# Edge stage: the gate's SiLU kept in PSUM in place of an SBUF copy, with the per-step order of tensor, scalar and vector work rearranged

A Trainium2 kernel in raw Bass, reviewed for correctness before it was run.

## The reference

~~~python
import numpy as np
import jax
import jax.numpy as jnp
def _softmax(x, axis=-1):
    return jax.nn.softmax(x, axis=axis)
def _gelu(x):
    return jax.nn.gelu(x, approximate=True)
def _silu(x):
    return jax.nn.silu(x)
def _sigmoid(x):
    return jax.nn.sigmoid(x)
def _layernorm(x, axis=-1, eps=1e-05):
    m = jnp.mean(x, axis=axis, keepdims=True)
    v = jnp.var(x, axis=axis, keepdims=True)
    return (x - m) / jnp.sqrt(v + eps)
def _scatter_add(tgt, idx, src, axis=0):
    return tgt.at[idx].add(src)
def _segment_sum(src, seg, n):
    return jax.ops.segment_sum(src, seg, n)
kernel_name = 'mk_gnn_resnorm_d2_gnn_r8_eefc10'
def setup_inputs(seed: int=0):
    np.random.seed(seed)
    _w = jnp.asarray
    def _rec_inputs():
        import jax
        import jax.numpy as jnp
        _gk = jax.random.key(seed)
        x = -0.0003713 + 1 * jax.random.normal(jax.random.fold_in(_gk, 1), (6250, 256), jnp.float32)
        src = jax.random.randint(jax.random.fold_in(_gk, 2), (200000,), 0, 6250, jnp.int32)
        dst = jnp.minimum((6250 * jax.random.uniform(jax.random.fold_in(_gk, 3), (200000,)) ** 2.0).astype(jnp.int32), 49999)
        _o = jnp.argsort(dst, stable=True)
        src = src[_o]
        dst = dst[_o]
        edge_attr_64 = 0.000151818 + 1.00006 * jax.random.normal(jax.random.fold_in(_gk, 11), (200000, 64), jnp.float32)
        edge_weight = jax.random.uniform(jax.random.fold_in(_gk, 13), (200000,), jnp.float32, 0.0, 4.99999)
        return (x, src, dst, edge_attr_64, edge_weight)
    x, src, dst, edge_attr_64, edge_weight = _rec_inputs()
    def _L0_gnn_setup():
        import jax, jax.numpy as jnp
        import numpy as np
        N, IN_CH, HEADS, OUT_CH, E = (6250, 256, 4, 64, 100000)
        key = jax.random.key(seed)
        k1, k2, k3, k4, k5 = jax.random.split(key, 5)
        x = jax.random.normal(k1, (N, IN_CH), dtype=jnp.float32)
        edge_index = jax.random.randint(k2, (2, E), 0, N, dtype=jnp.int64)
        bw = float(np.sqrt(6.0 / (IN_CH + HEADS * OUT_CH)))
        ba = float(np.sqrt(6.0 / (HEADS + OUT_CH)))
        weight = jax.random.uniform(k3, (IN_CH, HEADS * OUT_CH), jnp.float32, -bw, bw)
        attn_l = jax.random.uniform(k4, (HEADS, OUT_CH), jnp.float32, -ba, ba)
        attn_r = jax.random.uniform(k5, (HEADS, OUT_CH), jnp.float32, -ba, ba)
        return {'x': x, 'edge_index': edge_index, 'weight': weight, 'attn_l': attn_l, 'attn_r': attn_r}
    _L0_gnn_all = _L0_gnn_setup()
    _L0_gnn_in = {k: v for k, v in _L0_gnn_all.items() if k in ('weight', 'attn_l', 'attn_r')}
    del _L0_gnn_all
    def _L1_gnn_setup():
        import jax, jax.numpy as jnp
        import numpy as np
        H = 256
        R = 64
        N = 2500
        E = 40000
        CUTOFF_LO = 0.0
        CUTOFF_UP = 5.0
        LN_EPS = 1e-05
        def _layernorm(x, g, b):
            mu = jnp.mean(x, axis=-1, keepdims=True)
            var = jnp.var(x, axis=-1, keepdims=True)
            return (x - mu) * jax.lax.rsqrt(var + LN_EPS) * g + b
        def _cosine_cutoff(r):
            c = 0.5 * (jnp.cos(r * (jnp.pi / CUTOFF_UP)) + 1.0)
            return c * (r < CUTOFF_UP).astype(r.dtype)
        key = jax.random.key(seed)
        ks = jax.random.split(key, 16)
        def xavier(k, shape):
            fan_in, fan_out = (shape[1], shape[0])
            lim = np.sqrt(6.0 / (fan_in + fan_out))
            return jax.random.uniform(k, shape, jnp.float32, -lim, lim)
        x = jax.random.normal(ks[0], (N, H), jnp.float32)
        edge_index = jax.random.randint(ks[1], (2, E), 0, N, jnp.int64)
        edge_weight = jax.random.uniform(ks[2], (E,), jnp.float32, 0.0, CUTOFF_UP)
        edge_attr = jax.random.normal(ks[3], (E, R), jnp.float32)
        return {'x': x, 'edge_index': edge_index, 'edge_weight': edge_weight, 'edge_attr': edge_attr, 'ln_g': jnp.ones((H,), jnp.float32), 'ln_b': jnp.zeros((H,), jnp.float32), 'Wq': xavier(ks[4], (H, H)), 'bq': jnp.zeros((H,), jnp.float32), 'Wk': xavier(ks[5], (H, H)), 'bk': jnp.zeros((H,), jnp.float32), 'Wv': xavier(ks[6], (H, H)), 'bv': jnp.zeros((H,), jnp.float32), 'Wo': xavier(ks[7], (H, H)), 'bo': jnp.zeros((H,), jnp.float32), 'Wdk': xavier(ks[8], (H, R)), 'bdk': jnp.zeros((H,), jnp.float32), 'Wdv': xavier(ks[9], (H, R)), 'bdv': jnp.zeros((H,), jnp.float32)}
    _L1_gnn_all = _L1_gnn_setup()
    _L1_gnn_in = {k: v for k, v in _L1_gnn_all.items() if k in ('ln_g', 'ln_b', 'Wq', 'bq', 'Wk', 'bk', 'Wv', 'bv', 'Wo', 'bo', 'Wdk', 'bdk', 'Wdv', 'bdv')}
    del _L1_gnn_all
    return {'x': x, 'src': src, 'dst': dst, 'edge_attr_64': edge_attr_64, 'edge_weight': edge_weight, 'L0_gnn_weight': _L0_gnn_in['weight'], 'L0_gnn_attn_l': _L0_gnn_in['attn_l'], 'L0_gnn_attn_r': _L0_gnn_in['attn_r'], 'L1_gnn_ln_g': _L1_gnn_in['ln_g'], 'L1_gnn_ln_b': _L1_gnn_in['ln_b'], 'L1_gnn_Wq': _L1_gnn_in['Wq'], 'L1_gnn_bq': _L1_gnn_in['bq'], 'L1_gnn_Wk': _L1_gnn_in['Wk'], 'L1_gnn_bk': _L1_gnn_in['bk'], 'L1_gnn_Wv': _L1_gnn_in['Wv'], 'L1_gnn_bv': _L1_gnn_in['bv'], 'L1_gnn_Wo': _L1_gnn_in['Wo'], 'L1_gnn_bo': _L1_gnn_in['bo'], 'L1_gnn_Wdk': _L1_gnn_in['Wdk'], 'L1_gnn_bdk': _L1_gnn_in['bdk'], 'L1_gnn_Wdv': _L1_gnn_in['Wdv'], 'L1_gnn_bdv': _L1_gnn_in['bdv']}
def reference(x, src, dst, edge_attr_64, edge_weight, L0_gnn_weight, L0_gnn_attn_l, L0_gnn_attn_r, L1_gnn_ln_g, L1_gnn_ln_b, L1_gnn_Wq, L1_gnn_bq, L1_gnn_Wk, L1_gnn_bk, L1_gnn_Wv, L1_gnn_bv, L1_gnn_Wo, L1_gnn_bo, L1_gnn_Wdk, L1_gnn_bdk, L1_gnn_Wdv, L1_gnn_bdv):
    import jax
    import jax.numpy as jnp
    def _L0_gnn_ref(x, edge_index, weight, attn_l, attn_r):
        import jax, jax.numpy as jnp
        import numpy as np
        N, IN_CH, HEADS, OUT_CH, E = (6250, 256, 4, 64, 100000)
        heads, out_ch = attn_l.shape
        n = x.shape[0]
        xt = jnp.matmul(x, weight).reshape(-1, heads, out_ch)
        row, col = (edge_index[0], edge_index[1])
        alpha_l = jnp.einsum('ehd,hd->eh', xt[row], attn_l)
        alpha_r = jnp.einsum('ehd,hd->eh', xt[col], attn_r)
        alpha = jax.nn.softmax(jax.nn.leaky_relu(alpha_l + alpha_r, 0.01), axis=1)
        tmp = jnp.einsum('nh,nhd->nd', alpha[:n], xt[col[:n]])
        out = jnp.broadcast_to(tmp[:, None, :], (n, heads, out_ch))
        return out.reshape(n, heads * out_ch)
    def _L1_gnn_ref(x, edge_index, edge_weight, edge_attr, ln_g, ln_b, Wq, bq, Wk, bk, Wv, bv, Wo, bo, Wdk, bdk, Wdv, bdv):
        import jax, jax.numpy as jnp
        import numpy as np
        H = 256
        R = 64
        N = 2500
        E = 40000
        CUTOFF_LO = 0.0
        CUTOFF_UP = 5.0
        LN_EPS = 1e-05
        def _layernorm(x, g, b):
            mu = jnp.mean(x, axis=-1, keepdims=True)
            var = jnp.var(x, axis=-1, keepdims=True)
            return (x - mu) * jax.lax.rsqrt(var + LN_EPS) * g + b
        def _cosine_cutoff(r):
            c = 0.5 * (jnp.cos(r * (jnp.pi / CUTOFF_UP)) + 1.0)
            return c * (r < CUTOFF_UP).astype(r.dtype)
        src = edge_index[0]
        dst = edge_index[1]
        x_norm = _layernorm(x, ln_g, ln_b)
        q = x_norm @ Wq.T + bq
        k = x_norm @ Wk.T + bk
        v = x_norm @ Wv.T + bv
        dk = jax.nn.silu(edge_attr @ Wdk.T + bdk)
        dv = jax.nn.silu(edge_attr @ Wdv.T + bdv)
        q_i = q[dst]
        k_j = k[src]
        v_j = v[src]
        attn = jnp.sum(q_i * k_j * dk, axis=1)
        attn = jax.nn.silu(attn) * _cosine_cutoff(edge_weight)
        msg = v_j * dv * attn[:, None]
        agg = jax.ops.segment_sum(msg, dst, num_segments=x.shape[0])
        out = agg @ Wo.T + bo
        return x + out
    edge_index = jnp.stack([src, dst])
    x = _layernorm(x + _L0_gnn_ref(x, edge_index, L0_gnn_weight, L0_gnn_attn_l, L0_gnn_attn_r), axis=-1)
    x = _layernorm(x + _L1_gnn_ref(x, edge_index, edge_weight, edge_attr_64, L1_gnn_ln_g, L1_gnn_ln_b, L1_gnn_Wq, L1_gnn_bq, L1_gnn_Wk, L1_gnn_bk, L1_gnn_Wv, L1_gnn_bv, L1_gnn_Wo, L1_gnn_bo, L1_gnn_Wdk, L1_gnn_bdk, L1_gnn_Wdv, L1_gnn_bdv), axis=-1)
    return x
_drawn_inputs = setup_inputs
def setup_inputs(seed=0):
    import zlib
    import numpy as np
    out = dict(_drawn_inputs(seed))
    spreads = {'L1_gnn_ln_g': (1.0, 0.2),
     'L1_gnn_ln_b': (0.0, 0.1),
     'L1_gnn_bq': (0.0, 0.1),
     'L1_gnn_bk': (0.0, 0.1),
     'L1_gnn_bv': (0.0, 0.1),
     'L1_gnn_bo': (0.0, 0.396),
     'L1_gnn_bdk': (0.0, 0.1),
     'L1_gnn_bdv': (0.0, 0.1)}
    factors = {}
    for name, (base, spread) in spreads.items():
        noise = np.random.default_rng([zlib.crc32(name.encode()), seed]).standard_normal(out[name].shape)
        drawn = base * np.exp(spread * noise) if base else spread * noise
        out[name] = jnp.asarray(drawn.astype(out[name].dtype))
    for name, factor in factors.items():
        out[name] = (out[name] * factor).astype(out[name].dtype)
    return out
~~~

## The kernel before

This version passed the check below.

Parts that the change does not touch are left out, as marked.

~~~python
import math
from contextlib import ExitStack
import concourse.bass as bass
from concourse import mybir
P = 128
F32 = mybir.dt.float32
F32R = mybir.dt.float32r
BF16 = mybir.dt.bfloat16
I32 = mybir.dt.int32
U32 = mybir.dt.uint32
ALU = mybir.AluOpType
ACT = mybir.ActivationFunctionType
AX = mybir.AxisListType
EPS = 1e-5
BIASED = 20
SLOPE = 0.01
CUTOFF = 5.0
H = 256
HEADS = 4
DH = H // HEADS
R = 64
LOT = 10
GROUP = 4
SPAN = P * GROUP
BLOCK_TILES = 16
BLOCK = P * BLOCK_TILES
def gnn_kernel(nc, x, x_turned, src_tiles, dst_tiles, edge_weight_tiles, src_first, dst_first, attr_groups, n_edges,
               weight, attn_l, attn_r, ln_g, ln_b, wqkv_t, bqkv, wo_t, bo, wd_t, bd, out):
    N = x.shape[0]
    BLOCKS = src_tiles.shape[1] // BLOCK_TILES
    TILES = -(-N // P)
    NP = (TILES + 1) * P
    FULL, REST = N // P, N % P
    TAB = H + 2 * HEADS
    SPARE_TILES, SPARE_ROWS = divmod(BLOCKS * BLOCK - n_edges, P)
    assert SPARE_TILES <= BLOCKS
    xt_tab = nc.dram_tensor("xt_tab", (TILES * P, TAB), F32, kind="Internal").ap()
    left_tab = nc.dram_tensor("left_tab", (TILES * P, HEADS), F32, kind="Internal").ap()
    q_tab = nc.dram_tensor("q_tab", (NP, 2 * H), F32, kind="Internal").ap()
    kv_tab = nc.dram_tensor("kv_tab", (TILES * P, 2 * H), F32, kind="Internal").ap()
    sum_tab = nc.dram_tensor("sum_tab", (NP, H), F32, kind="Internal").ap()
    with ExitStack() as top:
        def keep(name, shape, dt):
            return top.enter_context(nc.sbuf_tensor(name, shape, dt))
# ... lines 45 to 66 left out
        hot_t = keep("hot_t", [P, 2, GROUP, P], F32R)
        weighed_hot = keep("weighed_hot", [P, 2, GROUP, P], F32)
        with nc.cleanup_on_exit(), ExitStack() as ctx:
            def sb(name, shape, dt):
                return ctx.enter_context(nc.sbuf_tensor(name, shape, dt))
            def psum(name, shape, dt):
                return ctx.enter_context(nc.psum_tensor(name, shape, dt))
            def sem(name):
                return nc.alloc_semaphore(name=name)
# ... lines 76 to 78 left out
            SLOTS = 6
# ... lines 80 to 118 left out
            PAIRS = range(0, TILES, 2)
            LOTS = LOT // 2
            stored = [sem(f"stored{j}") for j in range(LOTS)]
            projected, projected_copied = sem("projected"), sem("projected_copied")
            with nc.Block() as block:
# ... lines 124 to 186 left out
                def _(act):
                    nc.scalar.preload_act_table(ACT.Sin)
                    def copy_projected(t):
                        act.wait_ge(projected, t + 1)
                        if t >= LOT:
                            act.wait_ge(stored[t % LOT // 2], 32 * (t // LOT))
                        nc.scalar.copy(xt_out[:, t % LOT, :], xt_ps[:, t % SLOTS, 0:TAB]).then_inc(projected_copied, 1)
                    def round_weights():
                        act.wait_ge(wd_landed, 64)
                        nc.scalar.copy(wd_hi_lo[:], wd_raw[:]).then_inc(wd_rounded, 1)
                        nc.scalar.copy(wd_bias[0:R, :], wd_raw[0:R, :]).then_inc(wd_rounded, 1)
                        nc.scalar.copy(wd_bias[R:P, :], bd_raw[R:P, :]).then_inc(wd_rounded, 1)
                    def sine():
                        act.wait_ge(angle_ready, 1)
# ... lines 201 to 230 left out
                def _(dve):
# ... lines 232 to 252 left out
                    nc.vector.tensor_copy(b_wide[:], ln_apart[:].unsqueeze(2).broadcast_to([P, 2, P])).then_inc(b_ready, 1)
                    for t in (hot, weighed_hot):
                        nc.vector.memset(t[:], 0.0)
                    for t in (high, hot_t, q_win):
# ... lines 257 to 311 left out
        edge_stage(nc, dict(
            ident_bf=ident_bf, iota=iota, steps=steps, src_tiles=src_tiles, dst_f=dst_f, cut=cut, window_f=window_f, walk=walk, total=total,
            wd_hi_lo=wd_hi_lo, wd_bias=wd_bias, q_tab=q_tab, kv_tab=kv_tab, sum_tab=sum_tab, attr_groups=attr_groups,
            high=high, low=low, q_win=q_win, hot=hot, hot_t=hot_t, weighed_hot=weighed_hot, NP=NP, N=N, BLOCKS=BLOCKS))
        output_stage(nc, dict(
            x_sb=x_sb, ident=ident, wo=wo, bo_half=bo_half, sum_tab=sum_tab, out=out, N=N))
class Scope:
    def __init__(self, nc, ctx, prefix):
        self.nc, self.ctx, self.prefix = nc, ctx, prefix
    def sb(self, name, shape, dt):
        return self.ctx.enter_context(self.nc.sbuf_tensor(self.prefix + name, shape, dt))
    def psum(self, name, shape, dt):
        return self.ctx.enter_context(self.nc.psum_tensor(self.prefix + name, shape, dt))
    def sem(self, name):
        return self.nc.alloc_semaphore(name=self.prefix + name)
    def sems(self, name, n):
        return [self.sem(f"{name}{j}") for j in range(n)]
def layer0(nc, shared):
# ... lines 330 to 332 left out
    C = 5
    HEAD = (2, 3, 3, 4)
    EARLY = len(HEAD)
    LATER, LAST = divmod(TILES - sum(HEAD), C)
    SIZES = HEAD + (C,) * LATER + ((LAST,) if LAST else ())
    CHUNKS = len(SIZES)
    STARTS = [sum(SIZES[:g]) for g in range(CHUNKS)]
    assert sum(SIZES) == TILES
    CHUNK_OF = [g for g in range(CHUNKS) for _ in range(SIZES[g])]
    RING = 2 * C
    DST_RING = 3 * C
    OUT = 6
    SLOTS = 3
    with nc.cleanup_on_exit(), ExitStack() as ctx:
# ... lines 347 to 397 left out
        with nc.Block() as block:
# ... lines 399 to 473 left out
            def _(act):
# ... lines 475 to 479 left out
                def round_q(t):
                    act.wait_ge(q_done, t + 1)
                    if t >= OUT:
                        act.wait_ge(q_stored[t % OUT], 16 * (t // OUT))
                    nc.scalar.copy(q_out[:, t % OUT, 0:H], q_ps[:, t % SLOTS, 0:H]).then_inc(q_high, 1)
                def copy_kv(t):
                    act.wait_ge(kv_done, t + 1)
                    if t >= OUT:
                        act.wait_ge(kv_stored[t % OUT], 16 * (t // OUT))
                    nc.scalar.copy(kv_out[:, t % OUT, :], kv_ps[:, t % SLOTS, :]).then_inc(kv_copied, 1)
                def evacuate(t):
                    if 0 <= t < TILES:
# ... lines 492 to 643 left out
                        scores(0)
                        centre(0)
                    queries(late)
                    late = leaving[4:]
                    if g < CHUNKS:
                        alphas(g)
                    queries(leaving[0:1])
                    if g < CHUNKS:
                        mix(g, leaving[1:3])
                        invert(g)
                        shifts(g)
                        if g < EARLY:
                            scores(g + 1)
                            centre(g + 1)
                    else:
                        queries(leaving[1:3])
                    queries(leaving[3:4])
                queries(late)
                queries(range(TILES, TILES + 3))
class Visits:
    KINDS = {"cur": (3, 1), "prev": (2, 1), "prev2": (1, 1), "now16": (16, 16), "next16": (32, 16), "now32": (32, 32), "late32": (16, 32)}
    def __init__(self, eng, name, kinds):
        self.eng, self.kinds = eng, kinds.split()
        self.cur, self.prev, self.prev2, self.now16, self.next16, self.now32, self.late32 = (
            eng.alloc_register(f"{name}_{x}") if x in self.kinds else None
            for x in ("cur", "prev", "prev2", "now16", "next16", "now32", "late32"))
        for register, kind in self.registers():
            eng.reg_mov(register, self.KINDS[kind][0])
    def registers(self):
        every = {"cur": self.cur, "prev": self.prev, "prev2": self.prev2, "now16": self.now16, "next16": self.next16,
                 "now32": self.now32, "late32": self.late32}
        return [(every[kind], kind) for kind in self.kinds]
    def of(self, c, lag):
        return self.cur if c >= lag else self.prev
    def of_last(self, c, lag):
        assert c >= lag
        return self.prev
    def before(self, c, lag):
        return self.prev if c >= lag else self.prev2
    def step(self):
        for register, kind in self.registers():
            self.eng.reg_add(register, register, self.KINDS[kind][1])
def edge_stage(nc, shared):
    ident_bf, iota, steps, src_tiles, dst_f, cut, window_f, walk, total, wd_hi_lo, wd_bias = (
        shared[n] for n in ("ident_bf", "iota", "steps", "src_tiles", "dst_f", "cut", "window_f", "walk", "total", "wd_hi_lo", "wd_bias"))
    q_tab, kv_tab, sum_tab, attr_groups, NP, N, BLOCKS = (
        shared[n] for n in ("q_tab", "kv_tab", "sum_tab", "attr_groups", "NP", "N", "BLOCKS"))
    high, low, q_win, hot, hot_t, weighed_hot = (shared[n] for n in ("high", "low", "q_win", "hot", "hot_t", "weighed_hot"))
    G = GROUP
    GROUPS = BLOCK_TILES // G
    HALF = BLOCK_TILES // 2
    with nc.cleanup_on_exit(), ExitStack() as ctx:
        scope = Scope(nc, ctx, "e_")
        sb, psum, sem, sems = scope.sb, scope.psum, scope.sem, scope.sems
        attr = sb("attr", [P, GROUPS, SPAN], F32)
        idx = sb("idx", [P, BLOCK_TILES], I32)
        kv = sb("kv", [P, BLOCK_TILES, 2 * H], F32)
        q_next = sb("q_next", [P, 2 * H], F32)
        place = sb("place", [P, BLOCK_TILES], BF16)
        gated = sb("gated", [P, BLOCK_TILES, 2 * H], F32)
        gate = sb("gate", [P, G, 2 * H], F32)
        dot = sb("dot", [P, BLOCK_TILES], F32)
        silu_dot = sb("silu_dot", [P, BLOCK_TILES], F32)
        cut_now = sb("cut_now", [P, BLOCK_TILES], F32)
        attn = sb("attn", [P, BLOCK_TILES], F32)
        sums = sb("sums", [P, H], F32)
        prior = sb("prior", [P, H], F32)
        gate_ps = psum("gate_ps", [P, G, 2 * H], F32)
        q_ps = psum("q_ps", [P, G, H], F32)
        hot_ps = psum("hot_ps", [P, 2 * G, P], BF16)
        sum_ps = psum("sum_ps", [P, 2 * H], F32)
        attr_landed, idx_landed, q_landed = sems("attr_landed", GROUPS), sems("idx_landed", 2), sem("q_landed")
        q_ready, idx_free = sem("q_ready"), sems("idx_free", 2)
        kv_landed = [sems(f"kv_landed{i}_", 2) for i in range(GROUPS)]
        stored, prior_landed, all_stored = sem("stored"), sem("prior_landed"), sem("all_stored")
        high_ready, low_ready, hot_ready, turned, hot_t_ready = (
            sems(n, GROUPS) for n in ("high_ready", "low_ready", "hot_ready", "turned", "hot_t_ready"))
        gate_done, silu_ready, q_done, gated_ready, dotted, weighed_ready = (
            [sems(f"{n}{i}_", 2) for i in range(GROUPS)]
            for n in ("gate_done", "silu_ready", "q_done", "gated_ready", "dotted", "weighed_ready"))
        silu_dot_ready, attn_ready, summed = (sems(n, GROUPS) for n in ("silu_dot_ready", "attn_ready", "summed"))
        place_ready, cut_ready, sums_ready = sem("place_ready"), sem("cut_ready"), sem("sums_ready")
        go, row_ready, rest_zero, pool_ready, act_ready, dve_ready = (
            sem(n) for n in ("go", "row_ready", "rest_zero", "pool_ready", "act_ready", "dve_ready"))
        FEW = 2
        first_row = sb("first_row", [FEW, 1], I32)
        def visits(eng, t):
            return eng.value_load(walk[0:1, 0, bass.ds(t, 1)], min_val=1, max_val=-(-N // P))
        def all_visits(eng):
            return eng.value_load(total[0:1, 0:1], min_val=BLOCKS, max_val=BLOCKS * -(-N // P))
        def window_row(eng, first, r):
            return nc.s_assert_within(first + r * P, 0, NP - P,
                                      skip_runtime_bounds_check_because="a window starts at or below the largest dst")
        def slot(c, lag):
            return (c - lag) % GROUPS
        def pair(s, p):
            return slice(s * G + 2 * p, s * G + 2 * p + 2)
        def preset(eng, group, lag):
            for i, s in enumerate(group):
                eng.sem_inc(s, 2 if i + lag < GROUPS else 1)
        with nc.Block() as block:
            @block.sync
            def _(sp):
                visit = Visits(sp, "sp_e", "prev prev2 now16 next16")
                row_before, row_before2 = sp.alloc_register("sp_row_before"), sp.alloc_register("sp_row_before2")
                sp.reg_mov(row_before, 0)
                sp.reg_mov(row_before2, 0)
                def load_attr(c, t):
                    sp.wait_ge(go, 1)
                    sp.wait_ge(low_ready[c], visit.prev)
                    part = attr_groups[bass.ds(t * (GROUPS * R) + c * R, R), :]
                    sp.dma_start(attr[0:R, c, :], part).then_inc(attr_landed[c], 16)
                    sp.dma_start(attr[R:P, c, :], part).then_inc(attr_landed[c], 16)
                def load_idx(half, t):
                    sp.wait_ge(go, 1)
                    sp.wait_ge(idx_free[half], visit.prev)
                    sp.dma_start(idx[:, half * HALF:(half + 1) * HALF],
                                 src_tiles[:, bass.ds(t * BLOCK_TILES + half * HALF, HALF)]).then_inc(idx_landed[half], 16)
                def rows_of(register):
                    row = nc.s_assert_within(sp.snap(register), 0, NP - P,
                                             skip_runtime_bounds_check_because="it is a window's first row")
# ... lines 765 to 797 left out
            def _(pool):
                visit = Visits(pool, "pool_e", "cur prev now16 now32 late32")
                pool.sem_inc(go, 1)
                pool.sem_inc(idx_free[0], 2)
                pool.sem_inc(idx_free[1], 1)
                FREED = 3
                AHEAD = 10
                def gather(k):
                    pool.indirect_dma_start(kv[:, k, :], None, kv_tab,
                                            bass.IndirectOffsetOnAxis(ap=idx[:, k:k + 1], axis=0)).then_inc(kv_landed[k // G][k % G // 2], 16)
                def gather_half(half):
                    pool.wait_ge(go, 1)
                    pool.wait_ge(idx_landed[half], visit.now16)
                    for k in range(half * HALF, (half + 1) * HALF):
                        if k % 2 == 0:
                            nearer = (k - AHEAD) % BLOCK_TILES
                            pool.wait_ge(go, 1)
                            pool.wait_ge(gated_ready[nearer // G][nearer % G // 2], visit.of(k, AHEAD))
                            pool.wait_ge(go, 1)
                            pool.wait_ge(gated_ready[k // G][k % G // 2], visit.prev)
                        gather(k)
                        if k == half * HALF + FREED - 1:
                            before = 1 - half
                            for s in (2 * before, 2 * before + 1):
                                for p in range(2):
                                    pool.wait_ge(kv_landed[s][p], visit.now32 if half else visit.late32)
                            pool.sem_inc(idx_free[before], 1)
                nc.gpsimd.memset(first_row[:], 0).then_inc(row_ready, 1)
                nc.gpsimd.memset(kv[:, 2 * G:3 * G, :], 0.0).then_inc(pool_ready, 1)
                pool.wait_ge(row_ready, 1)
                pool.wait_ge(pool_ready, 1)
                pool.wait_ge(rest_zero, 1)
                for k in range(2 * G, BLOCK_TILES, 2):
                    pool.indirect_dma_start(kv[0:FEW, k, :], None, kv_tab,
                                            bass.IndirectOffsetOnAxis(ap=first_row[:], axis=0)).then_inc(kv_landed[k // G][k % G // 2], 16)
                with pool.Fori(0, all_visits(pool)):
                    gather_half(0)
                    gather_half(1)
                    visit.step()
            @block.tensor
            def _(pe):
                visit = Visits(pe, "pe_e", "cur prev prev2")
                preset(pe, turned, 0)
                for p in range(2):
                    preset(pe, [s[p] for s in gate_done], 1)
                    preset(pe, [s[p] for s in q_done], 1)
                preset(pe, summed, 4)
                def segment_sum(c, p):
                    pe.wait_ge(weighed_ready[c][p], visit.prev)
                    if c == 0 and p == 0:
                        pe.wait_ge(sums_ready, visit.prev2)
                    for k in (2 * p, 2 * p + 1):
                        last = nc.tensor.matmul(sum_ps[:, 0:H], weighed_hot[:, c % 2, k, :], gated[:, c * G + k, H:2 * H],
                                                start=(c == 0 and k == 0), stop=(c == GROUPS - 1 and k == G - 1))
                    if p == 1:
                        last.then_inc(summed[c], 1)
                def gates(c, p):
                    s = slot(c, 1)
                    if p == 0:
                        pe.wait_ge(low_ready[s], visit.of(c, 1))
                    pe.wait_ge(silu_ready[slot(c, 2)][p], visit.of(c, 2))
                    for k in (2 * p, 2 * p + 1):
                        cols = slice(k * P, (k + 1) * P)
                        nc.tensor.matmul(gate_ps[:, k, :], high[:, s % 2, cols], wd_hi_lo[:], start=True, stop=False)
                        last = nc.tensor.matmul(gate_ps[:, k, :], low[:, s % 2, cols], wd_bias[:], start=False, stop=True)
                    last.then_inc(gate_done[s][p], 1)
                def turn_hot(c):
                    pe.wait_ge(hot_ready[c], visit.cur)
                    pe.wait_ge(hot_t_ready[slot(c, 1)], visit.of(c, 1))
                    for k in range(G):
                        last = nc.tensor.transpose(hot_ps[:, k, :], hot[:, c, :, k], ident_bf[:])
                    last.then_inc(turned[c], 1)
                def gather_q(c, p, of):
                    s = slot(c, 1)
                    if p == 0:
                        pe.wait_ge(hot_t_ready[s], of(c, 1))
                        if s == 0:
                            pe.wait_ge(q_ready, visit.cur)
                    pe.wait_ge(dotted[slot(c, 2)][p], of(c, 2))
                    for k in (2 * p, 2 * p + 1):
                        nc.tensor.matmul(q_ps[:, k, :], hot_t[:, s % 2, k, :], q_win[:, 0:H], start=True, stop=False)
                        last = nc.tensor.matmul(q_ps[:, k, :], hot_t[:, s % 2, k, :], q_win[:, H:2 * H], start=False, stop=True)
                    last.then_inc(q_done[s][p], 1)
                pe.wait_ge(dve_ready, 1)
                with pe.Fori(0, all_visits(pe)):
                    for c in range(GROUPS):
                        gates(c, 0)
                        gates(c, 1)
                        segment_sum(c, 0)
                        segment_sum(c, 1)
                        turn_hot(c)
                        of = visit.of
                        if c == GROUPS - 1:
                            visit.step()
                            of = visit.of_last
                        gather_q(c, 0, of)
                        gather_q(c, 1, of)
                for c in range(GROUPS):
                    for p in range(2):
                        segment_sum(c, p)
                        if c == 0:
                            gates(c, p)
                            gather_q(c, p, visit.of)
            @block.scalar
            def _(act):
                visit = Visits(act, "act_e", "cur prev prev2 now16 now32")
                preset(act, high_ready, 0)
                preset(act, hot_t_ready, 0)
                preset(act, silu_dot_ready, 3)
                act.sem_inc(q_ready, 2)
                for p in range(2):
                    preset(act, [s[p] for s in silu_ready], 1)
                    preset(act, [s[p] for s in weighed_ready], 3)
                def silu_of_dot(c):
                    s = slot(c, 3)
                    act.wait_ge(dotted[s][1], visit.of(c, 3))
                    nc.scalar.activation(silu_dot[:, s * G:(s + 1) * G], dot[:, s * G:(s + 1) * G], ACT.Silu).then_inc(silu_dot_ready[s], 1)
                def round_attr(c):
                    act.wait_ge(attr_landed[c], visit.now32)
                    act.wait_ge(gate_done[slot(c, 2)][1], visit.of(c, 2))
                    nc.scalar.copy(high[:, c % 2, :], attr[:, c, :]).then_inc(high_ready[c], 1)
                def silu(c, p):
                    s = slot(c, 1)
                    act.wait_ge(gated_ready[slot(c, 2)][p], visit.of(c, 2))
                    act.wait_ge(gate_done[s][p], visit.of(c, 1))
                    nc.scalar.activation(gate[:, 2 * p:2 * p + 2, :], gate_ps[:, 2 * p:2 * p + 2, :], ACT.Silu).then_inc(silu_ready[s][p], 1)
                def take_window():
                    act.wait_ge(q_landed, visit.now16)
                    act.wait_ge(q_done[GROUPS - 1][1], visit.prev)
                    nc.scalar.copy(q_win[:], q_next[:]).then_inc(q_ready, 1)
                def weigh(c):
                    s = slot(c, 3)
                    act.wait_ge(attn_ready[s], visit.of(c, 3))
                    if c == 0:
                        act.wait_ge(summed[GROUPS - 1], visit.prev2)
                    else:
                        act.wait_ge(summed[c - 1], visit.prev)
                    for k in range(G):
                        last = nc.scalar.activation(weighed_hot[:, s % 2, k, :], hot[:, s, :, k], ACT.Copy, scale=attn[:, s * G + k:s * G + k + 1])
                        if k % 2:
                            last.then_inc(weighed_ready[s][k // 2], 1)
                def copy_hot(c):
                    act.wait_ge(turned[c], visit.cur)
                    act.wait_ge(q_done[slot(c, 2)][1], visit.of(c, 2))
                    nc.scalar.copy(hot_t[:, c % 2, :, :], hot_ps[:, 0:G, :]).then_inc(hot_t_ready[c], 1)
                for k in range(0, G, 2):
                    last = nc.scalar.copy(gate[:, k:k + 2, :], weighed_hot[:].rearrange("p a k n -> p a (k n)"))
                last.then_inc(act_ready, 1)
                nc.scalar.preload_act_table(ACT.Silu)
                act.wait_ge(dve_ready, 1)
                with act.Fori(0, all_visits(act)):
                    for c in range(GROUPS):
                        silu_of_dot(c)
                        if c == 1:
                            take_window()
                        round_attr(c)
                        silu(c, 0)
                        silu(c, 1)
                        weigh(c)
                        copy_hot(c)
                    visit.step()
                for c in range(GROUPS - 1):
                    silu_of_dot(c)
                    if c == 0:
                        silu(c, 0)
                        silu(c, 1)
                    weigh(c)
            @block.vector
            def _(dve):
                nc.vector.memset(kv[:, 3 * G:BLOCK_TILES, :], 0.0).then_inc(rest_zero, 1)
                visit = Visits(dve, "dve_e", "cur prev now16 now32 late32")
                preset(dve, low_ready, 0)
                preset(dve, hot_ready, 0)
                preset(dve, attn_ready, 3)
                for p in range(2):
                    preset(dve, [s[p] for s in gated_ready], 2)
                    preset(dve, [s[p] for s in dotted], 2)
                dve.sem_inc(place_ready, 2)
                dve.sem_inc(cut_ready, 2)
                nc.vector.memset(sums[:], 0.0).then_inc(sums_ready, 1)
                for t in (dot, silu_dot, attn, cut_now):
                    nc.vector.memset(t[:], 0.0)
                for t in (gated[:, 0:2 * G, H:2 * H], q_ps[:]):
                    last = nc.vector.memset(t, 0.0)
                last.then_inc(dve_ready, 1)
                def gate_rows(c, p):
                    s = slot(c, 2)
                    dve.wait_ge(kv_landed[s][p], visit.now32 if c >= 2 else visit.late32)
                    dve.wait_ge(silu_ready[s][p], visit.of(c, 2))
                    nc.vector.tensor_tensor(gated[:, pair(s, p), :], kv[:, pair(s, p), :], gate[:, 2 * p:2 * p + 2, :],
                                            ALU.mult).then_inc(gated_ready[s][p], 1)
                def dot_rows(c, p):
                    s = slot(c, 2)
                    dve.wait_ge(gated_ready[s][p], visit.of(c, 2))
                    dve.wait_ge(q_done[s][p], visit.of(c, 2))
                    for k in (2 * p, 2 * p + 1):
                        rows = gated[:, s * G + k, 0:H]
                        last = nc.vector.tensor_tensor_reduce(rows, rows, q_ps[:, k, :], 1.0, 0.0,
                                                              ALU.mult, ALU.add, dot[:, s * G + k:s * G + k + 1])
                    last.then_inc(dotted[s][p], 1)
                def attend(c):
                    s = slot(c, 3)
                    cols = slice(s * G, (s + 1) * G)
                    if c == 3:
                        dve.wait_ge(cut_ready, visit.cur)
                    dve.wait_ge(silu_dot_ready[s], visit.of(c, 3))
                    nc.vector.tensor_tensor(attn[:, cols], silu_dot[:, cols], cut_now[:, cols], ALU.mult).then_inc(attn_ready[s], 1)
                def one_hot(c):
                    dve.wait_ge(weighed_ready[c][1], visit.prev)
                    if c == 0:
                        dve.wait_ge(place_ready, visit.cur)
                    nc.vector.tensor_tensor(hot[:, c, :, :], iota[:], place[:, c * G:(c + 1) * G].unsqueeze(1).broadcast_to([P, P, G]),
                                            ALU.is_equal).then_inc(hot_ready[c], 1)
                def low_attr(c):
                    dve.wait_ge(high_ready[c], visit.cur)
                    nc.vector.tensor_tensor(low[0:R, c % 2, :], attr[0:R, c, :], high[0:R, c % 2, :], ALU.subtract).then_inc(low_ready[c], 1)
                def take_sums():
                    dve.wait_ge(stored, visit.now16)
                    dve.wait_ge(go, 1)
                    dve.wait_ge(prior_landed, visit.now16)
                    dve.wait_ge(summed[GROUPS - 1], visit.prev)
                    nc.vector.tensor_tensor(sums[:], sum_ps[:, 0:H], prior[:], ALU.add).then_inc(sums_ready, 1)
                dve.wait_ge(dve_ready, 1)
                dve.wait_ge(pool_ready, 1)
                dve.wait_ge(act_ready, 1)
                gate_rows(0, 0)
                with dve.Fori(0, BLOCKS) as t:
                    n = visits(dve, t)
                    with dve.Fori(0, n) as r:
                        for c in range(GROUPS):
                            if c:
                                gate_rows(c, 0)
                            gate_rows(c, 1)
                            if c == 0:
                                dve.wait_ge(hot_ready[GROUPS - 1], visit.prev)
                                nc.vector.tensor_scalar(place[:], dst_f[:, bass.ds(t * BLOCK_TILES, BLOCK_TILES)], window_f[:, bass.ds(t, 1)],
                                                        steps[:, bass.ds(r, 1)], ALU.subtract, ALU.subtract).then_inc(place_ready, 1)
                            if c == 0:
                                dot_rows(c, 0)
                                one_hot(c)
                            else:
                                one_hot(c)
                                dot_rows(c, 0)
                            dot_rows(c, 1)
                            low_attr(c)
                            attend(c)
                            if c == 2:
                                dve.wait_ge(attn_ready[GROUPS - 1], visit.prev)
                                nc.vector.tensor_copy(cut_now[:], cut[:, bass.ds(t * BLOCK_TILES, BLOCK_TILES)]).then_inc(cut_ready, 1)
                            if c == GROUPS - 1:
                                take_sums()
                        visit.step()
                        gate_rows(0, 0)
                for c in range(GROUPS - 1):
                    if c == 1:
                        gate_rows(c, 0)
                    if c < 2:
                        gate_rows(c, 1)
                        dot_rows(c, 0)
                        dot_rows(c, 1)
                    attend(c)
                take_sums()
def output_stage(nc, shared):
    x_sb, ident, wo, bo_half, sum_tab, out, N = (
        shared[n] for n in ("x_sb", "ident", "wo", "bo_half", "sum_tab", "out", "N"))
    COUNT = -(-N // P)
    SLOTS = 3
    C = 6
    NORM_LAG = 4
    def cut_up(sizes):
        parts, at = [], 0
        while at < COUNT:
            size = min(sizes[min(len(parts), len(sizes) - 1)], COUNT - at)
            parts.append(range(at, at + size))
            at += size
        return parts
    pieces = cut_up((1, 1, 2, 4, 8))
    whole = (COUNT - 6) // C
    chunks = cut_up((C,) * whole + (4, 2, 1))
    chunk_after = {min(part[-1] + NORM_LAG, COUNT - 1): [] for part in chunks}
    for g, part in enumerate(chunks):
        chunk_after[min(part[-1] + NORM_LAG, COUNT - 1)].append(g)
    piece_of = {t: i for i, part in enumerate(pieces) for t in part}
    with nc.cleanup_on_exit(), ExitStack() as ctx:
        scope = Scope(nc, ctx, "o_")
        sb, psum, sem, sems = scope.sb, scope.psum, scope.sem, scope.sems
        sums = sb("sums", [P, COUNT, H], F32)
        sums_t = sb("sums_t", [P, SLOTS, 2 * P], F32)
        stats = sb("stats", [P, COUNT, 6], F32)
        mean_var = sb("mean_var", [P, COUNT, 2], F32)
        eps = sb("eps", [P, 1], F32)
        spread_of = sb("spread_of", [P, COUNT], F32)
        rstd = sb("rstd", [P, COUNT], F32)
        shift = sb("shift", [P, COUNT], F32)
        turned_ps = psum("turned_ps", [P, 2, 512], F32)
        out_ps = psum("out_ps", [P, SLOTS, 512], F32)
        landed, stored = sems("landed", len(pieces)), sem("stored")
        rest_ready = sem("rest_ready")
        turned, turned_copied, done, sum_ready, stat_ready, result_ready = (
            sem(n) for n in ("turned", "turned_copied", "done", "sum_ready", "stat_ready", "result_ready"))
        eps_ready, var_ready, root_ready, rstd_ready, shift_ready = (
            sem(n) for n in ("eps_ready", "var_ready", "root_ready", "rstd_ready", "shift_ready"))
        def span(part):
            return slice(part[0], part[-1] + 1)
        with nc.Block() as block:
            @block.sync
            def _(sp):
                for i, part in enumerate(pieces):
                    sp.dma_start(sums[:, span(part), :],
                                 sum_tab[part[0] * P:(part[-1] + 1) * P, :].rearrange("(i p) c -> p i c", p=P)).then_inc(landed[i], 16)
                for t in range(COUNT):
# ... lines 1109 to 1140 left out
            def _(act):
                def copy_turned(t):
                    act.wait_ge(turned, t + 1)
                    if t >= SLOTS:
                        act.wait_ge(done, t - SLOTS + 1)
                    nc.scalar.copy(sums_t[:, t % SLOTS, :], turned_ps[:, t % 2, 0:H]).then_inc(turned_copied, 1)
                def root(g):
                    if g == 0:
# ... lines 1149 to 1208 left out
def kernel(x, src, dst, edge_attr_64, edge_weight, L0_gnn_weight, L0_gnn_attn_l, L0_gnn_attn_r, L1_gnn_ln_g, L1_gnn_ln_b,
# ... lines 1210 to 1246 left out
    args = {n: nc.dram_tensor(f"{n}_dram", v.shape, mybir.dt.from_np(v.dtype), kind="ExternalInput").ap() for n, v in arrays.items()}
    out = nc.dram_tensor("out_dram", x.shape, F32, kind="ExternalOutput").ap()
# ... lines 1249 to 1252 left out
~~~

## The change

The edge stage stops copying the activated gate into an SBUF buffer. ScalarE applies SiLU in place on `gate_ps` and VectorE multiplies the gathered rows straight from PSUM, which frees the `gate` buffer and drops one wait on ScalarE. The tensor engine therefore waits for the multiply rather than for the activation before it refills a pair of gate banks. The work of each step is reordered in half-group pairs on all three engines so that they overlap more closely.

~~~diff
--- before.py
+++ after.py
@@ -700,9 +700,8 @@
         kv = sb("kv", [P, BLOCK_TILES, 2 * H], F32)
         q_next = sb("q_next", [P, 2 * H], F32)
         place = sb("place", [P, BLOCK_TILES], BF16)
         gated = sb("gated", [P, BLOCK_TILES, 2 * H], F32)
-        gate = sb("gate", [P, G, 2 * H], F32)
         dot = sb("dot", [P, BLOCK_TILES], F32)
         silu_dot = sb("silu_dot", [P, BLOCK_TILES], F32)
         cut_now = sb("cut_now", [P, BLOCK_TILES], F32)
         attn = sb("attn", [P, BLOCK_TILES], F32)
@@ -854,9 +853,9 @@
                 def gates(c, p):
                     s = slot(c, 1)
                     if p == 0:
                         pe.wait_ge(low_ready[s], visit.of(c, 1))
-                    pe.wait_ge(silu_ready[slot(c, 2)][p], visit.of(c, 2))
+                    pe.wait_ge(gated_ready[slot(c, 2)][p], visit.of(c, 2))
                     for k in (2 * p, 2 * p + 1):
                         cols = slice(k * P, (k + 1) * P)
                         nc.tensor.matmul(gate_ps[:, k, :], high[:, s % 2, cols], wd_hi_lo[:], start=True, stop=False)
                         last = nc.tensor.matmul(gate_ps[:, k, :], low[:, s % 2, cols], wd_bias[:], start=False, stop=True)
@@ -878,20 +877,21 @@
                         nc.tensor.matmul(q_ps[:, k, :], hot_t[:, s % 2, k, :], q_win[:, 0:H], start=True, stop=False)
                         last = nc.tensor.matmul(q_ps[:, k, :], hot_t[:, s % 2, k, :], q_win[:, H:2 * H], start=False, stop=True)
                     last.then_inc(q_done[s][p], 1)
                 pe.wait_ge(dve_ready, 1)
+                pe.wait_ge(act_ready, 1)
                 with pe.Fori(0, all_visits(pe)):
                     for c in range(GROUPS):
+                        segment_sum(c, 0)
                         gates(c, 0)
-                        gates(c, 1)
-                        segment_sum(c, 0)
                         segment_sum(c, 1)
                         turn_hot(c)
+                        gather_q(c, 0, visit.of)
+                        gates(c, 1)
                         of = visit.of
                         if c == GROUPS - 1:
                             visit.step()
                             of = visit.of_last
-                        gather_q(c, 0, of)
                         gather_q(c, 1, of)
                 for c in range(GROUPS):
                     for p in range(2):
                         segment_sum(c, p)
@@ -917,11 +917,10 @@
                     act.wait_ge(gate_done[slot(c, 2)][1], visit.of(c, 2))
                     nc.scalar.copy(high[:, c % 2, :], attr[:, c, :]).then_inc(high_ready[c], 1)
                 def silu(c, p):
                     s = slot(c, 1)
-                    act.wait_ge(gated_ready[slot(c, 2)][p], visit.of(c, 2))
                     act.wait_ge(gate_done[s][p], visit.of(c, 1))
-                    nc.scalar.activation(gate[:, 2 * p:2 * p + 2, :], gate_ps[:, 2 * p:2 * p + 2, :], ACT.Silu).then_inc(silu_ready[s][p], 1)
+                    nc.scalar.activation(gate_ps[:, 2 * p:2 * p + 2, :], gate_ps[:, 2 * p:2 * p + 2, :], ACT.Silu).then_inc(silu_ready[s][p], 1)
                 def take_window():
                     act.wait_ge(q_landed, visit.now16)
                     act.wait_ge(q_done[GROUPS - 1][1], visit.prev)
                     nc.scalar.copy(q_win[:], q_next[:]).then_inc(q_ready, 1)
@@ -940,9 +939,9 @@
                     act.wait_ge(turned[c], visit.cur)
                     act.wait_ge(q_done[slot(c, 2)][1], visit.of(c, 2))
                     nc.scalar.copy(hot_t[:, c % 2, :, :], hot_ps[:, 0:G, :]).then_inc(hot_t_ready[c], 1)
                 for k in range(0, G, 2):
-                    last = nc.scalar.copy(gate[:, k:k + 2, :], weighed_hot[:].rearrange("p a k n -> p a (k n)"))
+                    last = nc.scalar.copy(gate_ps[:, k:k + 2, :], weighed_hot[:].rearrange("p a k n -> p a (k n)"))
                 last.then_inc(act_ready, 1)
                 nc.scalar.preload_act_table(ACT.Silu)
                 act.wait_ge(dve_ready, 1)
                 with act.Fori(0, all_visits(act)):
@@ -951,10 +950,10 @@
                         if c == 1:
                             take_window()
                         round_attr(c)
                         silu(c, 0)
+                        weigh(c)
                         silu(c, 1)
-                        weigh(c)
                         copy_hot(c)
                     visit.step()
                 for c in range(GROUPS - 1):
                     silu_of_dot(c)
@@ -983,9 +982,9 @@
                 def gate_rows(c, p):
                     s = slot(c, 2)
                     dve.wait_ge(kv_landed[s][p], visit.now32 if c >= 2 else visit.late32)
                     dve.wait_ge(silu_ready[s][p], visit.of(c, 2))
-                    nc.vector.tensor_tensor(gated[:, pair(s, p), :], kv[:, pair(s, p), :], gate[:, 2 * p:2 * p + 2, :],
+                    nc.vector.tensor_tensor(gated[:, pair(s, p), :], kv[:, pair(s, p), :], gate_ps[:, 2 * p:2 * p + 2, :],
                                             ALU.mult).then_inc(gated_ready[s][p], 1)
                 def dot_rows(c, p):
                     s = slot(c, 2)
                     dve.wait_ge(gated_ready[s][p], visit.of(c, 2))
@@ -1026,9 +1025,8 @@
                     with dve.Fori(0, n) as r:
                         for c in range(GROUPS):
                             if c:
                                 gate_rows(c, 0)
-                            gate_rows(c, 1)
                             if c == 0:
                                 dve.wait_ge(hot_ready[GROUPS - 1], visit.prev)
                                 nc.vector.tensor_scalar(place[:], dst_f[:, bass.ds(t * BLOCK_TILES, BLOCK_TILES)], window_f[:, bass.ds(t, 1)],
                                                         steps[:, bass.ds(r, 1)], ALU.subtract, ALU.subtract).then_inc(place_ready, 1)
@@ -1037,16 +1035,17 @@
                                 one_hot(c)
                             else:
                                 one_hot(c)
                                 dot_rows(c, 0)
+                            gate_rows(c, 1)
+                            attend(c)
                             dot_rows(c, 1)
                             low_attr(c)
-                            attend(c)
+                            if c == GROUPS - 1:
+                                take_sums()
                             if c == 2:
                                 dve.wait_ge(attn_ready[GROUPS - 1], visit.prev)
                                 nc.vector.tensor_copy(cut_now[:], cut[:, bass.ds(t * BLOCK_TILES, BLOCK_TILES)]).then_inc(cut_ready, 1)
-                            if c == GROUPS - 1:
-                                take_sums()
                         visit.step()
                         gate_rows(0, 0)
                 for c in range(GROUPS - 1):
                     if c == 1:
~~~

## The check

The check is the build for the chip, then a run in the instruction-level simulator with its race detector on. The run must end, and the outputs must be finite and agree with the reference within bounds. The ways it can end:

A. it passes
B. a data race: two accesses to the same memory (SBUF, PSUM or DRAM) that nothing orders, a PSUM bank conflict among them
C. a semaphore race: a wait that different increments can meet, or an increment or clear that is not ordered with a wait and can change what the wait sees
D. deadlock or hang: instructions wait on each other for ever, whether the build finds the cycle, the simulator stops, or the run times out
E. NaN or inf turns up in an output or on the way
F. wrong values: finite, but they differ from the reference by more than the check allows
G. a read of memory that was never written or still holds another tile's data, or an access out of bounds
H. the build refuses the kernel: no space, an operand or instruction that the hardware rules do not allow, or a check of the builder such as low-precision accumulation
I. the chip stops the program with an error

## The review, before the run

Notation: n = 4·visit + c, p is the pair. G is `gates`, S `silu`, GR `gate_rows`, DR `dot_rows`, GQ `gather_q`, SS `segment_sum`, W `weigh`, A `attend`, OH `one_hot`, TH `turn_hot`, CH `copy_hot`, RA `round_attr`, SD `silu_of_dot`.

**gate_ps (largest risk).** It now has three users per pair.
- G(n,p) writes, S(n,p) rewrites in place after `gate_done`, and GR(n+1,p) reads after `silu_ready`.
- G(n+1,p) waits for `gated_ready[slot(c, 2)][p]`, which is GR(n+1,p).
- The cycle is closed. The wait removed from `silu` is implied, because `gate_done` now follows `gated_ready`.
- Each k fills one 2 KiB bank, so pair 0 owns two banks and pair 1 the other two. Accesses to different pairs never share a bank.

**Counts of the new wait.** `gated_ready` is preset with lag 2: slots 0 and 1 hold 2, slots 2 and 3 hold 1.
- In visit v, `cur` = v+3 and `prev` = v+2.
- For c=2 and 3, slots 0 and 1 reach 2+v+1 = `cur`.
- For c=0 and 1, slots 2 and 3 reach 1+v+1 = `prev`.
- `of(c, 2)` gives exactly these. In visit 0, G(0,p) needs 2 and the preset is 1, so it really waits for GR(0,p).
- After V visits the epilogue needs V+2, which is 1 plus V+1 multiplies.

**Register step.** At c=3, `gather_q(c, 0, visit.of)` and `gates(c, 1)` run before `visit.step()` and use `cur`. GQ(3,1) runs after it and `of_last` returns the new `prev`, which equals the old `cur`. Correct.

**Deadlock.** Order per step:
- PE: SS0, G0, SS1, TH, GQ0, G1, GQ1.
- ACT: SD, (window), RA, S0, W, S1, CH.
- DVE: GR0, OH, DR0, GR1, A, DR1, low, (sums). At c=0, DR0 precedes OH and GR0 ran at the end of the previous visit.

Edges inside a step are GR0→G0→S0, OH→TH→CH, DR0→GQ0, window→GQ0, GR1→G1→S1, SD→A→W, DR1→GQ1, RA→low and SS1→sums. One valid order is SS0, GR0, SD, window, RA, G0, S0, SS1, OH, TH, DR0, GQ0, GR1, A, G1, W, S1, DR1, low, GQ1, CH, sums. The other waits among these three engines point to earlier steps.

GR keeps its sequence, so Pool's gather waits (ten tiles of lookahead) keep their order. G(0,0) now follows `take_sums` of the previous visit through SS(0,0), but it needs GR(0,0), which already follows `take_sums`. G(1,1) now follows the query window, but RA(1) and RA(2) already followed it on ScalarE.

The epilogue was traced too. S(0,1) needs G(0,1), which needs GQ(0,0) and so DR(0,0). GR(1,p) needs S(0,p). No cycle.

**Reuse of other buffers.**
- `gated`: GR(n) overwrites the slot read by SS(n−2). GR(n,0) follows S(n−1,0) and G(n−1,0), which is still after SS(n−2,1) on PE.
- `weighed_hot`: W(n) waits for `summed` of step n−1, the same parity.
- `high` and `low`: RA(n) waits for G(n−1,1), which follows G(n−1,0).
- `hot`: OH waits for W, and W follows the older CH and so the older TH.
- `q_ps` and `hot_ps` keep their waits. `sum_ps` keeps the `sums_ready` and `summed` waits.
- `cut_now` is copied after `attn_ready[GROUPS - 1]`; A(2) now precedes it by more.

**Uninitialised reads.** GR(0,p) of visit 0 reads `gate_ps` before any matmul. The two ScalarE copies zero all four k from `weighed_hot`, shapes [P, 2, 512] both. VectorE and now PE wait for `act_ready`.

**Hardware rules and numerics.** The PSUM writes are fp32. The multiply has one PSUM input, `kv` being SBUF. As the Trainium skill's page "PSUM — Partial Sum Buffer" states, ScalarE writes leave the written-bits alone; the next group opens with `start=True`, so it overwrites. The values are the same fp32 values as before. No reference to the removed `gate` remains in the shown code.

The place that deserves least trust is the SyncE body, which is not shown. Its order could matter, but the new dependencies that reach it already existed by another path.

A 91%, B 3%, C 1%, D 3%, E 0.5%, F 0.5%, G 0.5%, H 0.4%, I 0.1%.

Forecast: A

## The result

The version passed the check. It also gave the right result on a Trainium2 chip.

## Which parts matter

Each of these was run through the same check:

- the change without its part at lines 704 to 704 (from `gate = sb("gate", [P, G, 2 * H], F32)`) of the kernel before: passed the check
- the change without its part at lines 858 to 889 (from `pe.wait_ge(silu_ready[slot(c, 2)][p], visit.of(c, 2))`) of the kernel before: failed with a data race ("PsumBankConflict: PSUM bank conflict (core 0): PE WRITE(e_gate_ps) and the earlier Activation WRITE(e_gate_ps) both use PSUM bank 0, partitions 0-31, and nothing orders them: the earlier instruction is Activation instruction #274 and engine PE is only synchronized with Activation instructions through #273. Two engines may not access one 2048-byte PSUM bank within the same 32-partition quadrant at the same time, reads included and whether or not their bytes overlap (here partitions 0-127 on Activation and 0-127 on PE): the bank is one single-ported RAM pe")

## Why

The full change passed, and it gave the right result on a Trainium2 chip.

**Steady state of `gate_ps`.** Three engines now use the same banks.
- PE fills a pair of banks and signals `gate_done`.
- ScalarE waits with `act.wait_ge(gate_done[s][p], visit.of(c, 1))`, writes the SiLU in place and signals `silu_ready`.
- VectorE waits with `dve.wait_ge(silu_ready[s][p], visit.of(c, 2))` and multiplies.
- PE refills only after `pe.wait_ge(gated_ready[slot(c, 2)][p], visit.of(c, 2))`.

This closes the cycle, so the old `gated_ready` wait in `silu` can go. Each `k` is 512 fp32, one 2 KiB bank, so the two pairs share no bank.

Had PE kept waiting on `silu_ready` in the steady state, nothing found in the shown code would order its refill behind VectorE's read. That would be a bank conflict, or an overwritten gate. This slip alone was not run.

**The start.** ScalarE now zeroes `gate_ps` before the loop, and PE's first `gates(0, 0)` writes the same bank.
- The run without the part at lines 858 to 889 failed on a PE write to `e_gate_ps` against an earlier Activation write in bank 0.
- Counting explains it. With the old wait, `gates(0, 0)` asks for `silu_ready[2][0]` at 2. The preset with lag 1 already gives slots 0 to 2 the value 2, so the wait passes with no ScalarE activation done.
- From `c = 1` of the first visit the old wait needs a real increment: slot 3 holds 1 and needs 2. That orders PE after the previous SiLU write.
- The Activation write in the message is therefore most likely the zeroing copy. The message names that write by engine, tensor, bank and instruction number, not by source line.

The new version has two orders at this place.
- `gated_ready[2][0]` is preset to 1 and must reach 2, so PE waits for `gate_rows(0, 0)`, which stands after `dve.wait_ge(act_ready, 1)`.
- PE also has its own `pe.wait_ge(act_ready, 1)`. By the code it repeats an order that already runs through VectorE.

The failing run removed both, so it does not show which is needed.

**Register step.** At `c = 3`, `gather_q(c, 0, visit.of)` and `gates(c, 1)` stand before `visit.step()` and use `cur`. `gather_q(c, 1, of)` stands after it, and `of_last` returns `prev`, the same number. If the first of these had moved past the step with `visit.of`, it would have asked for one increment too many of both `hot_t_ready` and `dotted`. Those increments come from `copy_hot` and `dot_rows` of the next visit, which need a later PE `turn_hot` and `gather_q`, so PE would wait on work behind itself (not run).

**New orders on ScalarE and VectorE.**
- `attend(c)` waits on `silu_dot_ready`, which rests on the `dot_rows` of the step before. Moving it ahead of `dot_rows(c, 1)` adds no cycle.
- `weigh(c)` now precedes `silu(c, 1)`. It needs `attend(c)`, which stands after `gate_rows(c, 1)`, and the `silu` that `gate_rows(c, 1)` waits for is the previous step's.
- `take_sums()` and the `cut_now` copy run at different `c`, so swapping their text changes nothing.

**Operand rules.** `gate_ps` is fp32. The multiply takes one input from PSUM, with `kv` in SBUF. The Trainium skill's page "PSUM — Partial Sum Buffer" allows at most one. The next matmul opens with `start=True`, so the SiLU values are not accumulated onto.

**The buffer.** With the `gate` allocation put back the version still passed, so the pass does not rest on deleting it; the deletion returns space.

**Not settled.** No run separates the new wait, the `act_ready` line and the PE reorder. None tests the ScalarE or VectorE reorder alone.

## On a chip

A right result on a Trainium2 chip is reported. The Trainium skill's page "PSUM — Partial Sum Buffer" says colliding accesses to a bank and quadrant are neither arbitrated nor stalled, so safety on other timings rests on the semaphore order in the code, not on that result. No timing is shown, so whether the rearrangement is faster is open.

## The review in hindsight

The forecast was right. The deciding step was counting the new wait against its preset: "In visit 0, G(0,p) needs 2 and the preset is 1, so it really waits for GR(0,p)." Together with the fill, SiLU, multiply and refill cycle, it closes the bank hazard in every trip.

One pairing was not spelled out. The start-up copies were treated only under uninitialised reads: "The two ScalarE copies zero all four k". They are also ScalarE writes to banks that PE writes first in the loop, and that pairing is most likely the one that failed when the PE part was left out. The review did name what closes it, "VectorE and now PE wait for `act_ready`", and its own count closes it a second time, because `gate_rows(0, 0)` stands behind `dve.wait_ge(act_ready, 1)`; it did not list the pairing as a bank hazard.

The sentence "The other waits among these three engines point to earlier steps" was stated without listing the waits. The shown code bears it out for the moved calls.

## What to carry to other kernels

When a buffer moves from SBUF into the PSUM banks that a matmul fills, list every engine that touches the banks, start-up fills included, and check that the refill waits on the last reader rather than on a middle stage. Evaluate each such wait in the first trip against its preset. A wait that a preset already satisfies does not order the work whose increments it is meant to count, nor anything issued after the preset. The run without the PE part failed with a bank conflict between PE and ScalarE writes, which by the count above such a wait most likely left unordered.
